# A change to a kernel

A Trainium2 kernel in Tile for eight cores. Each change is traced through the code before it is run; then its result is given, and at the end why.

## The inputs

From the reference program:

~~~python
kernel_name = 'mk_adaln_d1_jaxref_r4_a59ed6'
~~~

The reference program's inputs, by name, type and shape, before any split over the cores:

~~~text
L0_attn_x: bfloat16 [1, 2048, 1024]
L0_attn_A_log: bfloat16 [1024, 16]
L0_attn_D: bfloat16 [1024]
L0_attn_x_proj_w: bfloat16 [64, 1024]
L0_attn_dt_proj_w: bfloat16 [1024, 32]
L0_attn_dt_proj_b: bfloat16 [1024]
L0_ffn_gate_w: bfloat16 [2752, 1024]
L0_ffn_up_w: bfloat16 [2752, 1024]
L0_ffn_down_w: bfloat16 [1024, 2752]
L0_ffn_gate_a: bfloat16 [16, 1024]
L0_ffn_gate_b: bfloat16 [2752, 16]
L0_ffn_up_a: bfloat16 [16, 1024]
L0_ffn_up_b: bfloat16 [2752, 16]
L0_ffn_down_a: bfloat16 [16, 2752]
L0_ffn_down_b: bfloat16 [1024, 16]
L0_c: bfloat16 [1, 1024]
L0_wmod: bfloat16 [1024, 6144]
~~~

## The kernel

This version passes the check below.

~~~python
import concourse.bass as bass
import concourse.tile as tile
from concourse import mybir
from concourse.masks import make_identity
BF = mybir.dt.bfloat16
F32 = mybir.dt.float32
ALU = mybir.AluOpType
ACT = mybir.ActivationFunctionType
AX = mybir.AxisListType
GROUPS = [list(range(8))]
MESH = ("core_a", "core_b", "hbm")
D = 1024
NT = 2048
NS = 16
HO = 344
HS = [128, 128, 88]
EPS = 1e-5
CHUNKS = [512, 512, 512, 256, 256]
DVE_HC = (6, 7, 14, 15)
def input_shard_spec():
    return {
        "L0_attn_A_log": (MESH, None),
        "L0_attn_D": (MESH,),
        "L0_attn_dt_proj_w": (MESH, None),
        "L0_attn_dt_proj_b": (MESH,),
        "L0_ffn_gate_w": (MESH, None),
        "L0_ffn_up_w": (MESH, None),
        "L0_ffn_gate_b": (MESH, None),
        "L0_ffn_up_b": (MESH, None),
        "L0_ffn_down_w": (None, MESH),
        "L0_ffn_down_a": (None, MESH),
    }
def kernel(tc, ins, outs):
    nc = tc.nc
    pid = nc.partition_id()
    x = ins["L0_attn_x"]
    wmod = ins["L0_wmod"]
    out = outs[0]
    cst = tc.tile_pool(name="cst", bufs=1)
    scn = tc.tile_pool(name="scn", bufs=2)
    psp = tc.tile_pool(name="psp", bufs=1, space=bass.MemoryType.PSUM)
    with cst as cst, scn as scn, psp as psp:
        ident = cst.tile([128, 128], BF, name="ident")
        onec = cst.tile([128, 1], BF, name="onec")
        mhalf = cst.tile([128, 1], F32, name="mhalf")
        hn = cst.tile([128, NS, 512], BF, name="hn")
        hTo = cst.tile([128, NT], BF, name="hTo")
        xcol = cst.tile([128, 16, 128], BF, name="xcol")
        dt = cst.tile([128, NT], F32, name="dt")
        Aneg = cst.tile([128, NS], F32, name="Aneg")
        dtb = cst.tile([128, 1], F32, name="dtb")
        gao = cst.tile([128, 1], F32, name="gao")
        sbo = cst.tile([128, 1], F32, name="sbo")
        cbo = cst.tile([128, 1], F32, name="cbo")
        BT = cst.tile([128, 16, NS], BF, name="BT")
        dgD = cst.tile([128, 128], BF, name="dgD")
        Er = cst.tile([128, D], BF, name="Er")
        gT = cst.tile([128, 8, HO], BF, name="gT")
        uT = cst.tile([128, 8, HO], BF, name="uT")
        dT = cst.tile([128, 3, D], BF, name="dT")
        bc_dram = nc.dram_tensor("bc_dram", [16, 8, 256], BF)
        pro_cm = tc.tile_pool(name="pro", bufs=1)
        pro = pro_cm.__enter__()
        cT = pro.tile([128, 8], BF, name="cT")
        nc.sync.dma_start(out=cT[:], in_=ins["L0_c"][0, :].rearrange("(p k) -> p k", p=128))
        xn = pro.tile([128, 2, D], BF, name="xn")
        for a in range(2):
            nc.sync.dma_start(out=xn[:, a, :], in_=x[0, bass.ds(pid * 256 + 128 * a, 128), :])
        wm = pro.tile([128, 8, 256], BF, name="wm")
        nc.scalar.dma_start(out=wm[:], in_=wmod[:, bass.ds(pid * 256, 256)].rearrange("(p k) c -> p k c", p=128))
        wx = pro.tile([64, D], BF, name="wx")
        nc.sync.dma_start(out=wx[:], in_=ins["L0_attn_x_proj_w"][:, :])
        wg = pro.tile([128, 4, 8, 128], BF, name="wg")
        for j in range(1):
            nc.scalar.dma_start(out=wg[:, j], in_=wmod[:, bass.ds(pid * 128 + 2048 + 1024 * j, 128)].rearrange("(p k) c -> p k c", p=128))
        al = pro.tile([128, NS], BF, name="al")
        dd = pro.tile([128, 1], BF, name="dd")
        dw = pro.tile([128, 32], BF, name="dw")
        db_ = pro.tile([128, 1], BF, name="db_")
        nc.gpsimd.dma_start(out=dw[:], in_=ins["L0_attn_dt_proj_w"][:, :])
        nc.gpsimd.dma_start(out=db_[:], in_=ins["L0_attn_dt_proj_b"][:].rearrange("(p o) -> p o", o=1))
        nc.gpsimd.dma_start(out=al[:], in_=ins["L0_attn_A_log"][:, :])
        nc.gpsimd.dma_start(out=dd[:], in_=ins["L0_attn_D"][:].rearrange("(p o) -> p o", o=1))
        make_identity(nc, ident[:])
        nc.vector.memset(onec[:], 1.0 / 1024)
        nc.vector.memset(mhalf[:], -0.5)
        th = pro.tile([128, 8], F32, name="th")
        sc = pro.tile([128, 8], BF, name="sc")
        nc.scalar.activation(th[:], cT[:], ACT.Tanh, scale=0.5)
        nc.vector.tensor_scalar(th[:], th[:], 0.5, 0.5, ALU.mult, ALU.add)
        nc.vector.tensor_tensor(sc[:], th[:], cT[:], ALU.mult)
        mp = psp.tile([128, 2], F32, name="mp", tag="sm")
        for j in range(2):
            for k in range(8):
                nc.tensor.matmul(mp[:, j:j + 1], wm[:, k, 128 * j:128 * j + 128], sc[:, k:k + 1], start=(k == 0), stop=(k == 7))
        ms = pro.tile([128, 2], F32, name="ms")
        nc.vector.tensor_copy(ms[:], mp[:])
        mg = pro.tile([128, 8, 2], F32, name="mg")
        with tc.collective(replica_groups=GROUPS, shared_outs=[mg[:]], sems=1) as cc:
            inc = cc.remote_dma_broadcast_einops(mg[:], ms[:], remote_sem=cc.sems[0], repeat="R p f -> S p R f")
            cc.wait_inc(cc.sems[0], inc, acquire=[mg[:]])
        xh = pro.tile([128, 2, D], BF, name="xh")
        xhT = pro.tile([128, 8, 256], BF, name="xhT")
        for a in range(2):
            st = pro.tile([128, 2, 6], F32, name="st", tag="st", bufs=2)
            mv = pro.tile([128, 2], F32, name="mv", tag="mv", bufs=2)
            rs = pro.tile([128, 1], F32, name="rs", tag="rs", bufs=2)
            for q in range(2):
                nc.vector.bn_stats(st[:, q, :], xn[:, a, 512 * q:512 * q + 512])
            nc.vector.bn_aggr(mv[:], st[:])
            nc.vector.tensor_scalar(rs[:], mv[:, 1:2], EPS, None, ALU.add)
            nc.gpsimd.tensor_tensor(rs[:], rs[:], mhalf[:], ALU.pow)
            nc.vector.tensor_scalar(xh[:, a, :], xn[:, a, :], mv[:, 0:1], rs[:], ALU.subtract, ALU.mult)
        for k2 in range(4):
            hp = psp.tile([128, 2, 2, 128], BF, name="hp", tag="gu", bufs=3)
            for k in range(2):
                for a in range(2):
                    nc.tensor.transpose(hp[:, k, a, :], xh[:, a, 256 * k2 + 128 * k:256 * k2 + 128 * k + 128], ident[:])
            dst = xhT[:, 2 * k2:2 * k2 + 2, :]
            src = hp[:].rearrange("p k a t -> p k (a t)")
            if k2 % 2 == 0:
                nc.vector.tensor_copy(dst, src)
            else:
                nc.scalar.copy(dst, src)
        xhTo = pro.tile([128, 8, 256], BF, name="xhTo")
        with tc.collective(replica_groups=GROUPS, shared_outs=[xhTo[:]], sems=1, stream="a") as cc:
            inc = cc.remote_dma_broadcast_einops(xhTo[:], xhT[:], remote_sem=cc.sems[0], rearrange="R p S f -> S p R f")
            cc.wait_inc(cc.sems[0], inc, acquire=[xhTo[:]])
        wxT = pro.tile([128, 8, 64], BF, name="wxT")
        wxp = psp.tile([128, 8, 64], BF, name="wxp", tag="gu", bufs=3)
        for k in range(8):
            nc.tensor.transpose(wxp[:, k, :], wx[:, 128 * k:128 * k + 128], ident[0:64, 0:64])
        nc.scalar.copy(wxT[:], wxp[:])
        dwp = psp.tile([32, 128], BF, name="dwp", tag="gu", bufs=3)
        nc.tensor.transpose(dwp[:], dw[:], ident[:])
        dwT = pro.tile([32, 128], BF, name="dwT")
        nc.scalar.copy(dwT[:], dwp[:])
        nc.scalar.activation(Aneg[:], al[:], ACT.Exp)
        nc.gpsimd.tensor_scalar(Aneg[:], Aneg[:], -1.0, None, ALU.mult)
        nc.gpsimd.tensor_copy(dtb[:], db_[:])
        mall = mg[:].rearrange("p r j -> p (r j)")
        ca1 = pro.tile([128, 8], F32, name="ca1")
        sab = pro.tile([128, 8], BF, name="sab")
        nc.vector.tensor_scalar(ca1[:], mall[:, 8:16], 1.0, None, ALU.add)
        nc.vector.tensor_copy(sab[:], mall[:, 0:8])
        wxs = pro.tile([128, 8, 64], BF, name="wxs")
        nc.vector.tensor_tensor(wxs[:], wxT[:], ca1[:].rearrange("p k -> p k ()").to_broadcast([128, 8, 64]), ALU.mult)
        xb = psp.tile([64, 1], F32, name="xb", tag="sm")
        for k in range(8):
            nc.tensor.matmul(xb[:], wxT[:, k, :], sab[:, k:k + 1], start=(k == 0), stop=(k == 7))
        xbs = pro.tile([64, 1], F32, name="xbs")
        nc.vector.tensor_copy(xbs[:], xb[:])
        xpp = psp.tile([64, 256], F32, name="xpp", tag="gu", bufs=3)
        for k in range(8):
            nc.tensor.matmul(xpp[:], wxs[:, k, :], xhT[:, k, :], start=(k == 0), stop=(k == 7))
        xps = pro.tile([64, 256], BF, name="xps")
        nc.scalar.activation(xps[:], xpp[:], ACT.Identity, bias=xbs[:])
        xpd = pro.tile([48, 8, 256], BF, name="xpd")
        with tc.collective(replica_groups=GROUPS, shared_outs=[xpd[:], bc_dram[:]], sems=2, stream="b") as cc:
            inc = cc.remote_dma_broadcast_einops(xpd[:], xps[0:48, :], remote_sem=cc.sems[0], repeat="R p f -> S p R f")
            inc2 = cc.remote_dma_broadcast_einops(bc_dram[:], xps[48:64, :], remote_sem=cc.sems[1], repeat="R p f -> S p R f")
            cc.wait_inc(cc.sems[0], inc, acquire=[xpd[:]])
            cc.wait_inc(cc.sems[1], inc2, acquire=[bc_dram[:]])
        def clamp(dst, src, n, half):
            sg = pro.tile([128, 8], F32, name="sg", tag="sg", bufs=2)
            nc.vector.tensor_scalar(sg[:, :n], src, 0.0, None, ALU.is_ge)
            nc.vector.tensor_scalar(sg[:, :n], sg[:, :n], 2.0 * half, -1.0 * half, ALU.mult, ALU.add)
            ng = pro.tile([128, 8], F32, name="ng", tag="ng", bufs=2)
            nc.vector.tensor_scalar(ng[:, :n], src, -1.0, 0.25, ALU.mult, ALU.max)
            nc.vector.tensor_tensor(dst, src, ng[:, :n], ALU.max)
            nc.vector.tensor_tensor(dst, dst, sg[:, :n], ALU.mult)
        gp_ = psp.tile([128, 1], F32, name="gap", tag="sm")
        for k in range(8):
            nc.tensor.matmul(gp_[:], wg[:, 0, k, :], sc[:, k:k + 1], start=(k == 0), stop=(k == 7))
        gas = pro.tile([128, 1], F32, name="gas")
        nc.vector.tensor_copy(gas[:], gp_[:])
        clamp(gao[:], gas[:], 1, 1.0)
        gaD = pro.tile([128, 1], F32, name="gaD")
        nc.vector.tensor_tensor(gaD[:], gao[:], dd[:], ALU.mult)
        nc.vector.tensor_scalar(dgD[:], ident[:], gaD[:], None, ALU.mult)
        sao = pro.tile([128, 2], F32, name="sao")
        nc.vector.tensor_copy(sao[:, 0:1], mall[:, bass.ds(pid, 1)])
        nc.vector.tensor_scalar(sao[:, 1:2], mall[:, bass.ds(pid + 8, 1)], 1.0, None, ALU.add)
        xf = xhTo[:].rearrange("p r t -> p (r t)")
        for q in range(4):
            nc.vector.tensor_scalar(hTo[:, 512 * q:512 * q + 512], xf[:, 512 * q:512 * q + 512], sao[:, 1:2], sao[:, 0:1], ALU.mult, ALU.add)
        xd = xpd[:].rearrange("p r t -> p (r t)")
        for q in range(2):
            btp = psp.tile([128, 8, NS], BF, name="btp", tag="sm")
            for b in range(8):
                t_ = (8 * q + b) * 128
                nc.tensor.transpose(btp[:, b, :], xd[32:48, t_:t_ + 128], ident[32:48, 32:48])
            nc.vector.tensor_copy(BT[:, 8 * q:8 * q + 8, :], btp[:])
        for q in range(4):
            dp = psp.tile([128, 512], F32, name="dp", tag="gu", bufs=3)
            nc.tensor.matmul(dp[:], dwT[:], xd[0:32, 512 * q:512 * q + 512], start=True, stop=True)
            nc.scalar.activation(dt[:, 512 * q:512 * q + 512], dp[:], ACT.Softplus, bias=dtb[:])
        bcv = bc_dram[:].rearrange("k r t -> k (r t)")
        NCH = len(CHUNKS)
        T0 = [sum(CHUNKS[:c]) for c in range(NCH)]
        events = []
        state = {"ffn": None}
        def at(t, fn):
            events.append((t, len(events), fn))
        def run_until(t):
            while events:
                events.sort(key=lambda e: (e[0], e[1]))
                if events[0][0] > t:
                    return
                events.pop(0)[2]()
        us, uts, dgs, cts, ans, hcs, zs = {}, {}, {}, {}, {}, {}, {}
        def load_c(c, q):
            t0, T = T0[c], CHUNKS[c]
            ct = scn.tile([128, 4, 512], BF, name="Ct", tag="Ct", bufs=4)
            nc.sync.dma_start(out=ct[:, :, :T], in_=bcv[4 * q:4 * q + 4, t0:t0 + T].rearrange("n t -> () n t").to_broadcast([128, 4, T]))
            cts[c, q] = ct
        def make_u(c):
            t0, T = T0[c], CHUNKS[c]
            u = scn.tile([128, 512], BF, name="u", tag="u")
            nc.vector.scalar_tensor_tensor(u[:, :T], dt[:, t0:t0 + T], gao[:], hTo[:, t0:t0 + T], ALU.mult, ALU.mult)
            us[c] = u
        def make_ut(c):
            nb = CHUNKS[c] // 128
            utp = psp.tile([128, 4, 128], BF, name="utp", tag="sm")
            for b in range(nb):
                nc.tensor.transpose(utp[:, b, :], us[c][:, 128 * b:128 * b + 128], ident[:])
            ut = scn.tile([128, 4, 128], BF, name="ut", tag="ut")
            nc.scalar.copy(ut[:, :nb], utp[:, :nb])
            uts[c] = ut
        def make_dg(c, b):
            db = scn.tile([128, NS, 128], BF, name="db", tag="db", bufs=8)
            nc.gpsimd.affine_select(out=db[:], in_=BT[:, T0[c] // 128 + b, :].rearrange("p n -> p n ()").to_broadcast([128, NS, 128]), pattern=[[0, NS], [-1, 128]], base=0, channel_multiplier=1, compare_op=ALU.is_equal, fill=0.0)
            dgs[c, b] = db
        def exp_(c, n):
            t0, T = T0[c], CHUNKS[c]
            an = scn.tile([128, 512], F32, name="an", tag="an", bufs=5)
            nc.scalar.activation(an[:, :T], dt[:, t0:t0 + T], ACT.Exp, scale=Aneg[:, n:n + 1])
            ans[c, n] = an
        bps = {}
        def mul_b(c, n):
            nb = CHUNKS[c] // 128
            bp = psp.tile([128, 512], F32, name="bp", tag="b", bufs=3)
            for b in range(nb):
                nc.tensor.matmul(bp[:, 128 * b:128 * b + 128], uts[c][:, b, :], dgs[c, b][:, n, :], start=True, stop=True, skip_group_check=True)
            bps[c, n] = bp
        def scan_(c, n):
            T = CHUNKS[c]
            init = hn[:, n, CHUNKS[c - 1] - 1:CHUNKS[c - 1]] if c else 0.0
            nc.vector.tensor_tensor_scan(hn[:, n, :T], ans[c, n][:, :T], bps[c, n][:, :T], init, ALU.mult, ALU.add)
        def mul_c(c, n):
            T = CHUNKS[c]
            ct = cts[c, n // 4]
            if n in DVE_HC:
                if n % 2:
                    hc = scn.tile([128, 2, 512], BF, name="hcv", tag="hcv", bufs=2)
                    nc.vector.tensor_tensor(hc[:, :, :T], hn[:, n - 1:n + 1, :T], ct[:, n % 4 - 1:n % 4 + 1, :T], ALU.mult)
                    hcs[c, n - 1], hcs[c, n] = hc[:, 0, :T], hc[:, 1, :T]
            else:
                hc = scn.tile([128, 512], BF, name="hc", tag="hc", bufs=6)
                nc.gpsimd.tensor_tensor(hc[:, :T], hn[:, n, :T], ct[:, n % 4, :T], ALU.mult)
                hcs[c, n] = hc[:, :T]
        def sum_z(c, n):
            t0, T = T0[c], CHUNKS[c]
            nb = T // 128
            if n == 0:
                zs[c] = psp.tile([128, 512], F32, name="z", tag="z", bufs=1)
            z = zs[c]
            nc.tensor.matmul(z[:, :T], ident[:], hcs[c, n], start=(n == 0), stop=False, skip_group_check=True)
            if n == NS - 1:
                nc.tensor.matmul(z[:, :T], dgD[:], hTo[:, t0:t0 + T], start=False, stop=False, skip_group_check=True)
                for b in range(nb):
                    nc.tensor.matmul(z[:, 128 * b:128 * b + 128], xcol[:, t0 // 128 + b, :], ident[:], start=False, stop=(b == nb - 1), skip_group_check=True)
        def plan_ffn(c, now):
            ffn = state["ffn"]
            T = CHUNKS[c]
            t0 = T0[c]
            nb = T // 128
            f = T / 512
            z = zs[c]
            v = {}
            def stats():
                x1 = ffn.tile([128, 512], BF, name="x1", tag="x1", bufs=3)
                sq = ffn.tile([128, 512], BF, name="sq", tag="sq", bufs=1)
                nc.scalar.copy(x1[:, :T], z[:, :T])
                nc.scalar.activation(sq[:, :T], z[:, :T], ACT.Square)
                sp = psp.tile([128, 4, 2], F32, name="sp", tag="sm")
                for b in range(nb):
                    nc.tensor.matmul(sp[:, b, 0:1], x1[:, 128 * b:128 * b + 128], onec[:], start=True, stop=True, skip_group_check=True)
                    nc.tensor.matmul(sp[:, b, 1:2], sq[:, 128 * b:128 * b + 128], onec[:], start=True, stop=True, skip_group_check=True)
                v["x1"], v["sp"] = x1, sp
            def stats2():
                ss = ffn.tile([128, 4, 2], F32, name="ss", tag="ss", bufs=2)
                nc.vector.tensor_copy(ss[:, :nb], v["sp"][:, :nb])
                sg = ffn.tile([128, 64], F32, name="sg", tag="sg", bufs=2)
                sg = sg[:, :16 * nb].rearrange("p (r b f) -> p r b f", r=8, b=nb)
                with tc.collective(replica_groups=GROUPS, shared_outs=[sg], sems=1, stream="s") as cc:
                    inc = cc.remote_dma_broadcast_einops(sg, ss[:, :nb], remote_sem=cc.sems[0], repeat="R p b f -> S p R b f")
                    cc.wait_inc(cc.sems[0], inc, acquire=[sg])
                v["sg"] = sg
            def norm1():
                sr = ffn.tile([128, 4, 2], F32, name="sr", tag="sr", bufs=1)
                nc.vector.tensor_reduce(sr[:, :nb], v["sg"].rearrange("p r b f -> p b f r"), AX.X, ALU.add)
                m2 = ffn.tile([128, 4], F32, name="m2", tag="m2", bufs=1)
                nc.vector.tensor_tensor(m2[:, :nb], sr[:, :nb, 0], sr[:, :nb, 0], ALU.mult)
                rn = ffn.tile([128, 4], F32, name="rn", tag="rn", bufs=1)
                nc.vector.scalar_tensor_tensor(m2[:, :nb], sr[:, :nb, 1], EPS, m2[:, :nb], ALU.add, ALU.subtract)
                nc.gpsimd.tensor_tensor(rn[:, :nb], m2[:, :nb], mhalf[:].to_broadcast([128, nb]), ALU.pow)
                v["sr"], v["rn"] = sr, rn
            def norm2():
                sr, rn = v["sr"], v["rn"]
                rnb = ffn.tile([128, 2, 4], BF, name="rnb", tag="rnb", bufs=1)
                nc.vector.tensor_copy(rnb[:, 0, :nb], rn[:, :nb])
                nc.vector.scalar_tensor_tensor(rnb[:, 1, :nb], sr[:, :nb, 0], -1.0, rn[:, :nb], ALU.mult, ALU.mult)
                rb = psp.tile([128, 512], F32, name="rb", tag="gu", bufs=3)
                nb_ = psp.tile([128, 512], F32, name="nb", tag="gu", bufs=3)
                for j, ps in enumerate((rb, nb_)):
                    for b in range(nb):
                        nc.tensor.matmul(ps[:, 128 * b:128 * b + 128], rnb[:, j, b:b + 1].to_broadcast([128, 128]), ident[:], start=True, stop=True, skip_group_check=True)
                v["rb"], v["nb"] = rb, nb_
            def norm3():
                h2 = ffn.tile([128, 512], BF, name="h2", tag="h2", bufs=2)
                t1 = ffn.tile([128, 512], F32, name="t1", tag="t1", bufs=1)
                nc.vector.tensor_tensor(t1[:, :T], v["x1"][:, :T], v["rb"][:, :T], ALU.mult)
                nc.vector.tensor_tensor(t1[:, :T], t1[:, :T], v["nb"][:, :T], ALU.add)
                nc.scalar.activation(h2[:, :T], t1[:, :T], ACT.Identity, bias=sbo[:], scale=cbo[:])
                v["h2"] = h2
            def gather():
                ha = ffn.tile([128, 8 * 512], BF, name="ha", tag="ha", bufs=2)
                ha = ha[:, :8 * T].rearrange("p (r t) -> p r t", r=8)
                with tc.collective(replica_groups=GROUPS, shared_outs=[ha], sems=1, stream="h") as cc:
                    inc = cc.remote_dma_broadcast_einops(ha, v["h2"][:, :T], remote_sem=cc.sems[0], repeat="R p f -> S p R f")
                    cc.wait_inc(cc.sems[0], inc, acquire=[ha])
                v["ha"] = ha
                v["hid"] = ffn.tile([128, 3, 512], BF, name="hid", tag="hid", bufs=2)
            def mm(k3, W, key):
                m, c0 = HS[k3], 128 * k3
                ps = psp.tile([128, 512], F32, name="g" + key, tag="gu", bufs=3)
                for k in range(8):
                    nc.tensor.matmul(ps[:m, :T], W[:, k, c0:c0 + m], v["ha"][:, k, :], start=(k == 0), stop=(k == 7))
                v[key, k3] = ps
            def act_g(k3):
                m = HS[k3]
                tn = ffn.tile([128, 512], BF, name="tn", tag="tn", bufs=2)
                nc.scalar.activation(tn[:m, :T], v["g", k3][:m, :T], ACT.Tanh, scale=0.5)
                nc.vector.scalar_tensor_tensor(tn[:m, :T], tn[:m, :T], 1.0, v["g", k3][:m, :T], ALU.add, ALU.mult)
                v["t", k3] = tn
            def act_u(k3):
                m = HS[k3]
                uu = ffn.tile([128, 512], BF, name="uu", tag="uu", bufs=2)
                nc.scalar.copy(uu[:m, :T], v["u", k3][:m, :T])
                nc.vector.tensor_tensor(v["hid"][:m, k3, :T], v["t", k3][:m, :T], uu[:m, :T], ALU.mult)
            def down(b, hh):
                if b == 0 and hh == 0:
                    v["pt"] = ffn.tile([128, 4, D], BF, name="pt", tag="pt", bufs=2)
                dp = psp.tile([128, 512], F32, name="dpp", tag="gu", bufs=3)
                nc.tensor.matmul(dp[:], v["x1"][:, 128 * b:128 * b + 128], Er[:, 512 * hh:512 * hh + 512], start=True, stop=False)
                for k3 in range(3):
                    m = HS[k3]
                    nc.tensor.matmul(dp[:], v["hid"][:m, k3, 128 * b:128 * b + 128], dT[:m, k3, 512 * hh:512 * hh + 512], start=False, stop=(k3 == 2))
                v["d", b, hh] = dp
            def evac(b, hh):
                nc.scalar.copy(v["pt"][:, b, 512 * hh:512 * hh + 512], v["d", b, hh][:])
            def scatter():
                pt = v["pt"][:, :nb]
                ro = ffn.tile([16, 4, D], BF, name="ro", tag="ro", bufs=1)
                ro = ro[:, :nb]
                with tc.collective(replica_groups=GROUPS, shared_outs=[ro], shared_ins=[pt], sems=1, stream="r") as cc:
                    inc = cc.remote_dma_broadcast_einops(ro, pt, remote_sem=cc.sems[0], reduce="R (S i) b f -> S i b f", op=ALU.add)
                    cc.wait_inc(cc.sems[0], inc, acquire=[ro], acquire_for_writing=[pt])
                v["ro"] = ro
            def spread():
                og = ffn.tile([128, 4, D], BF, name="og", tag="og", bufs=1)
                og = og[:, :nb]
                with tc.collective(replica_groups=GROUPS, shared_outs=[og], sems=1, stream="o") as cc:
                    inc = cc.remote_dma_broadcast_einops(og, v["ro"], remote_sem=cc.sems[0], repeat="R i b f -> S (R i) b f")
                    cc.wait_inc(cc.sems[0], inc, acquire=[og])
                v["og"] = og
            def store():
                nc.sync.dma_start(out=out[0, t0:t0 + T, :].rearrange("(b p) d -> p b d", p=128), in_=v["og"])
            stats()
            at(now + 1.6, stats2)
            at(now + 5.0, norm1)
            at(now + 6.2, norm2)
            at(now + 7.2, norm3)
            at(now + 9.0, gather)
            t = max(now + 11.5 + 2.9 * f, state.get("pe", 0.0))
            q = 2.5 * f
            for k3 in range(3):
                at(t, lambda k3=k3: mm(k3, gT, "g"))
                at(t + q, lambda k3=k3: act_g(k3))
                at(t + q, lambda k3=k3: mm(k3, uT, "u"))
                at(t + 2 * q, lambda k3=k3: act_u(k3))
                t += 2 * q
            t += 1.2
            for b in range(nb):
                for hh in range(2):
                    at(t, lambda b=b, hh=hh: down(b, hh))
                    at(t + 1.3, lambda b=b, hh=hh: evac(b, hh))
                    t += 1.25
            state["pe"] = t
            t = max(t + 2.0, state.get("ro", 0.0))
            at(t, scatter)
            t += 2.5 + 5.8 * f
            t = max(t, state.get("og", 0.0))
            at(t, spread)
            state["ro"] = t + 0.1
            t += 2.0 + 2.9 * f
            at(t, store)
            state["og"] = t + 0.1
        p = {}
        def late_loads():
            p["raw"] = []
            p["la"] = []
            gub = p["gub"] = pro.tile([128, 2, 3, 16], BF, name="gub")
            for j, nm in enumerate(("gate", "up")):
                t = pro.tile([128, 3, D], BF, name="raw_" + nm)
                src = ins[f"L0_ffn_{nm}_w"]
                nc.sync.dma_start(out=t[:, 0:2], in_=src[0:256, :].rearrange("(k p) d -> p k d", p=128))
                nc.sync.dma_start(out=t[0:88, 2, :], in_=src[256:344, :])
                p["raw"].append(t)
                src = ins[f"L0_ffn_{nm}_b"]
                la = pro.tile([16, D], BF, name=f"la{j}")
                nc.sync.dma_start(out=gub[:, j, 0:2, :], in_=src[0:256, :].rearrange("(k p) r -> p k r", p=128))
                nc.sync.dma_start(out=gub[0:88, j, 2, :], in_=src[256:344, :])
                nc.sync.dma_start(out=la[:], in_=ins[f"L0_ffn_{nm}_a"][:, :])
                p["la"].append(la)
            for j in range(1, 4):
                nc.sync.dma_start(out=wg[:, j], in_=wmod[:, bass.ds(pid * 128 + 2048 + 1024 * j, 128)].rearrange("(p k) c -> p k c", p=128))
            rawd = p["rawd"] = pro.tile([128, 8, HO], BF, name="rawd")
            nc.sync.dma_start(out=rawd[:], in_=ins["L0_ffn_down_w"][:, :].rearrange("(k p) h -> p k h", p=128))
            lda = p["lda"] = pro.tile([16, HO], BF, name="lda")
            nc.sync.dma_start(out=lda[:], in_=ins["L0_ffn_down_a"][:, :])
            ldb = p["ldb"] = pro.tile([128, 8, 16], BF, name="ldb")
            nc.sync.dma_start(out=ldb[:], in_=ins["L0_ffn_down_b"][:, :].rearrange("(k p) r -> p k r", p=128))
            nc.sync.dma_start(out=xcol[:], in_=x[0, :, bass.ds(pid * 128, 128)].rearrange("(b p) d -> p b d", p=128))
        def lora_t():
            gbT = p["gbT"] = pro.tile([16, 2, HO], BF, name="gbT")
            bp = psp.tile([16, 2, 3, 128], BF, name="bpp", tag="sm")
            for j in range(2):
                for k in range(3):
                    m = HS[k]
                    nc.tensor.transpose(bp[:, j, k, :m], p["gub"][:m, j, k, :], ident[:m, :m])
            for j in range(2):
                nc.scalar.copy(gbT[:, j, :], bp[:, j].rearrange("p k t -> p (k t)")[:, :HO])
        def w_in(j, k):
            wp = psp.tile([128, 512], F32, name="wp", tag="gu", bufs=3)
            nc.tensor.matmul(wp[:, :HO], p["la"][j][:, 128 * k:128 * k + 128], p["gbT"][:, j, :], start=True, stop=False, skip_group_check=True)
            for h in range(3):
                m = HS[h]
                nc.tensor.matmul(wp[:, 128 * h:128 * h + m], p["raw"][j][:m, h, 128 * k:128 * k + 128], ident[:m, :m], start=False, stop=(h == 2), skip_group_check=True)
            p["w", j, k] = wp
        def w_in2(j, k):
            nc.scalar.copy((gT, uT)[j][:, k, :], p["w", j, k][:, :HO])
        def late_mod():
            lp = psp.tile([128, 3], F32, name="lp", tag="sm")
            for j in range(3):
                for k in range(8):
                    nc.tensor.matmul(lp[:, j:j + 1], wg[:, j + 1, k, :], sc[:, k:k + 1], start=(k == 0), stop=(k == 7))
            p["lp"] = lp
        def late_mod2():
            lms = pro.tile([128, 3], F32, name="lms")
            nc.vector.tensor_copy(lms[:], p["lp"][:])
            nc.vector.tensor_copy(sbo[:], lms[:, 0:1])
            nc.vector.tensor_scalar(cbo[:], lms[:, 1:2], 1.0, None, ALU.add)
            gbo = pro.tile([128, 1], F32, name="gbo")
            clamp(gbo[:], lms[:, 2:3], 1, 0.5)
            gba = p["gba"] = pro.tile([128, 8, 1], F32, name="gba")
            with tc.collective(replica_groups=GROUPS, shared_outs=[gba[:]], sems=1, stream="c") as cc:
                inc = cc.remote_dma_broadcast_einops(gba[:], gbo[:], remote_sem=cc.sems[0], repeat="R p f -> S p R f")
                cc.wait_inc(cc.sems[0], inc, acquire=[gba[:]])
        def late_mod3():
            dgb = p["dgb"] = pro.tile([128, 8, 128], BF, name="dgb")
            for k in range(8):
                nc.vector.tensor_scalar(dgb[:, k, :], ident[:], p["gba"][:, k, :], None, ALU.mult)
            dbT = p["dbT"] = pro.tile([16, 8, 128], BF, name="dbT")
            for q in range(2):
                dbp = psp.tile([16, 4, 128], F32, name="dbp", tag="gu", bufs=3)
                for k in range(4):
                    nc.tensor.matmul(dbp[:, k, :], p["ldb"][:, 4 * q + k, :], dgb[:, 4 * q + k, :], start=True, stop=True, skip_group_check=True)
                nc.scalar.copy(dbT[:, 4 * q:4 * q + 4, :], dbp[:])
        def w_out(h, q):
            m = HS[h]
            wp = psp.tile([128, 512], F32, name="wp2", tag="gu", bufs=3)
            nc.tensor.matmul(wp[:m, :], p["lda"][:, 128 * h:128 * h + m], p["dbT"][:, 4 * q:4 * q + 4, :].rearrange("p k t -> p (k t)"), start=True, stop=False, skip_group_check=True)
            for k in range(4):
                nc.tensor.matmul(wp[:m, 128 * k:128 * k + 128], p["rawd"][:, 4 * q + k, 128 * h:128 * h + m], p["dgb"][:, 4 * q + k, :], start=False, stop=(k == 3), skip_group_check=True)
            p["wd", h, q] = wp
        def w_out2(h, q):
            m = HS[h]
            nc.scalar.copy(dT[:m, h, 512 * q:512 * q + 512], p["wd", h, q][:m, :])
        def plan_prep():
            late_loads()
            at(12.0, lora_t)
            t = 12.6
            for j in range(2):
                for k in range(8):
                    at(t, lambda j=j, k=k: w_in(j, k))
                    at(t + 1.2, lambda j=j, k=k: w_in2(j, k))
                    t += 0.75
            at(18.0, late_mod)
            at(19.0, late_mod2)
            at(24.0, late_mod3)
            t = 25.5
            for h in range(3):
                for q in range(2):
                    at(t, lambda h=h, q=q: w_out(h, q))
                    at(t + 1.2, lambda h=h, q=q: w_out2(h, q))
                    t += 0.8
        with tc.manual_schedule():
            nc.gpsimd.memset(Er[:], 0.0)
            nc.gpsimd.tensor_copy(Er[:, bass.ds(pid * 128, 128)], ident[:])
            make_u(0)
            make_ut(0)
            for b in range(CHUNKS[0] // 128):
                make_dg(0, b)
            for q in range(4):
                load_c(0, q)
            plan_prep()
            steps = [(c, n) for c in range(NCH) for n in range(NS)]
            for g in range(3):
                exp_(*steps[g])
            mul_b(*steps[0])
            mul_b(*steps[1])
            LAG = 3
            now = 0.0
            zdone = 0
            def flush_z(upto):
                nonlocal zdone
                while zdone < upto:
                    c, n = steps[zdone]
                    sum_z(c, n)
                    zdone += 1
                    if n == NS - 1:
                        if state["ffn"] is None:
                            run_until(31.0)
                            pro_cm.__exit__(None, None, None)
                            ffn_cm = tc.tile_pool(name="ffn", bufs=1, reuse_waits="tile")
                            state["cm"], state["ffn"] = ffn_cm, ffn_cm.__enter__()
                        plan_ffn(c, now)
            for g, (c, n) in enumerate(steps):
                d = 1.6 * CHUNKS[c] / 512
                run_until(now)
                if c + 1 < NCH:
                    nbn = CHUNKS[c + 1] // 128
                    if n == 4:
                        make_u(c + 1)
                    if n == 6:
                        make_ut(c + 1)
                    if n in (3, 6, 9, 12) and (n - 3) // 3 < nbn:
                        make_dg(c + 1, (n - 3) // 3)
                    if n % 4 == 2:
                        load_c(c + 1, n // 4)
                if g + 3 < len(steps):
                    exp_(*steps[g + 3])
                tail = n in (0, 1) and c > 0
                flush_z(g + 1 - LAG if n >= LAG or c == 0 else (16 * c if n >= 1 else 16 * c - 2))
                scan_(c, n)
                if g + 2 < len(steps):
                    mul_b(*steps[g + 2])
                mul_c(c, n)
                now += d
            flush_z(len(steps))
            run_until(1e9)
            state["cm"].__exit__(None, None, None)
~~~

## The check

Each version is built for the chip and then run in the instruction-level simulator with its race detector on. The run must end, and the outputs must be finite and agree with the reference within bounds. A version can fail by a data race, a semaphore race, a deadlock, NaN or inf, wrong values, a read of memory that it has not written, or a refusal by the build. The simulator fills memory that was never written with NaN and refuses most reads of bytes that still belong to an earlier tile. Tile gives a tile its slot at its first write; tiles of one tag take their slots in the order in which the code first writes them, while other ready work may be reordered; a deadlock over slots is found when the kernel is built.

## Change 1, to the kernel above

~~~diff
--- before.py
+++ after.py
@@ -19,6 +19,7 @@
 DVE_HC = (6, 7, 14, 15)
 def input_shard_spec():
     return {
+        "L0_attn_x": (None, MESH, None),
         "L0_attn_A_log": (MESH, None),
         "L0_attn_D": (MESH,),
         "L0_attn_dt_proj_w": (MESH, None),
@@ -45,7 +46,7 @@
         mhalf = cst.tile([128, 1], F32, name="mhalf")
         hn = cst.tile([128, NS, 512], BF, name="hn")
         hTo = cst.tile([128, NT], BF, name="hTo")
-        xcol = cst.tile([128, 16, 128], BF, name="xcol")
+        xTo = cst.tile([128, 8, 256], BF, name="xTo")
         dt = cst.tile([128, NT], F32, name="dt")
         Aneg = cst.tile([128, NS], F32, name="Aneg")
         dtb = cst.tile([128, 1], F32, name="dtb")
@@ -54,33 +55,40 @@
         cbo = cst.tile([128, 1], F32, name="cbo")
         BT = cst.tile([128, 16, NS], BF, name="BT")
         dgD = cst.tile([128, 128], BF, name="dgD")
-        Er = cst.tile([128, D], BF, name="Er")
         gT = cst.tile([128, 8, HO], BF, name="gT")
         uT = cst.tile([128, 8, HO], BF, name="uT")
         dT = cst.tile([128, 3, D], BF, name="dT")
         bc_dram = nc.dram_tensor("bc_dram", [16, 8, 256], BF)
         pro_cm = tc.tile_pool(name="pro", bufs=1)
         pro = pro_cm.__enter__()
-        cT = pro.tile([128, 8], BF, name="cT")
-        nc.sync.dma_start(out=cT[:], in_=ins["L0_c"][0, :].rearrange("(p k) -> p k", p=128))
         xn = pro.tile([128, 2, D], BF, name="xn")
         for a in range(2):
-            nc.sync.dma_start(out=xn[:, a, :], in_=x[0, bass.ds(pid * 256 + 128 * a, 128), :])
+            nc.sync.dma_start(out=xn[:, a, :], in_=x[0, 128 * a:128 * a + 128, :])
+        cT = pro.tile([128, 8], BF, name="cT")
+        nc.scalar.dma_start(out=cT[:], in_=ins["L0_c"][0, :].rearrange("(p k) -> p k", p=128))
         wm = pro.tile([128, 8, 256], BF, name="wm")
         nc.scalar.dma_start(out=wm[:], in_=wmod[:, bass.ds(pid * 256, 256)].rearrange("(p k) c -> p k c", p=128))
         wx = pro.tile([64, D], BF, name="wx")
         nc.sync.dma_start(out=wx[:], in_=ins["L0_attn_x_proj_w"][:, :])
-        wg = pro.tile([128, 4, 8, 128], BF, name="wg")
-        for j in range(1):
-            nc.scalar.dma_start(out=wg[:, j], in_=wmod[:, bass.ds(pid * 128 + 2048 + 1024 * j, 128)].rearrange("(p k) c -> p k c", p=128))
         al = pro.tile([128, NS], BF, name="al")
         dd = pro.tile([128, 1], BF, name="dd")
         dw = pro.tile([128, 32], BF, name="dw")
         db_ = pro.tile([128, 1], BF, name="db_")
-        nc.gpsimd.dma_start(out=dw[:], in_=ins["L0_attn_dt_proj_w"][:, :])
-        nc.gpsimd.dma_start(out=db_[:], in_=ins["L0_attn_dt_proj_b"][:].rearrange("(p o) -> p o", o=1))
-        nc.gpsimd.dma_start(out=al[:], in_=ins["L0_attn_A_log"][:, :])
-        nc.gpsimd.dma_start(out=dd[:], in_=ins["L0_attn_D"][:].rearrange("(p o) -> p o", o=1))
+        nc.sync.dma_start(out=dw[:], in_=ins["L0_attn_dt_proj_w"][:, :])
+        nc.sync.dma_start(out=db_[:], in_=ins["L0_attn_dt_proj_b"][:].rearrange("(p o) -> p o", o=1))
+        nc.sync.dma_start(out=al[:], in_=ins["L0_attn_A_log"][:, :])
+        nc.sync.dma_start(out=dd[:], in_=ins["L0_attn_D"][:].rearrange("(p o) -> p o", o=1))
+        wg = pro.tile([128, 4, 8, 128], BF, name="wg")
+        nc.sync.dma_start(out=wg[:, 0], in_=wmod[:, bass.ds(pid * 128 + 2048, 128)].rearrange("(p k) c -> p k c", p=128))
+        p = {"raw": [], "la": []}
+        p["gub"] = pro.tile([128, 2, 3, 16], BF, name="gub")
+        for j, nm in enumerate(("gate", "up")):
+            src = ins[f"L0_ffn_{nm}_b"]
+            la = pro.tile([16, D], BF, name=f"la{j}")
+            nc.sync.dma_start(out=p["gub"][:, j, 0:2, :], in_=src[0:256, :].rearrange("(k p) r -> p k r", p=128))
+            nc.sync.dma_start(out=p["gub"][0:88, j, 2, :], in_=src[256:344, :])
+            nc.sync.dma_start(out=la[:], in_=ins[f"L0_ffn_{nm}_a"][:, :])
+            p["la"].append(la)
         make_identity(nc, ident[:])
         nc.vector.memset(onec[:], 1.0 / 1024)
         nc.vector.memset(mhalf[:], -0.5)
@@ -95,6 +103,14 @@
                 nc.tensor.matmul(mp[:, j:j + 1], wm[:, k, 128 * j:128 * j + 128], sc[:, k:k + 1], start=(k == 0), stop=(k == 7))
         ms = pro.tile([128, 2], F32, name="ms")
         nc.vector.tensor_copy(ms[:], mp[:])
+        for j, nm in enumerate(("gate", "up")):
+            t = pro.tile([128, 3, D], BF, name="raw_" + nm)
+            nc.gpsimd.tensor_copy(t[0:1, 0, 0:1], ms[0:1, 0:1])
+            nc.gpsimd.tensor_copy(t[0:1, 2, 0:1], ms[0:1, 0:1])
+            src = ins[f"L0_ffn_{nm}_w"]
+            nc.sync.dma_start(out=t[:, 0:2], in_=src[0:256, :].rearrange("(k p) d -> p k d", p=128))
+            nc.sync.dma_start(out=t[0:88, 2, :], in_=src[256:344, :])
+            p["raw"].append(t)
         mg = pro.tile([128, 8, 2], F32, name="mg")
         with tc.collective(replica_groups=GROUPS, shared_outs=[mg[:]], sems=1) as cc:
             inc = cc.remote_dma_broadcast_einops(mg[:], ms[:], remote_sem=cc.sems[0], repeat="R p f -> S p R f")
@@ -155,6 +171,8 @@
             nc.tensor.matmul(xpp[:], wxs[:, k, :], xhT[:, k, :], start=(k == 0), stop=(k == 7))
         xps = pro.tile([64, 256], BF, name="xps")
         nc.scalar.activation(xps[:], xpp[:], ACT.Identity, bias=xbs[:])
+        spw = pro.tile([128, 1], F32, name="spw")
+        nc.scalar.activation(spw[0:64, :], xps[:, 0:1], ACT.Softplus)
         xpd = pro.tile([48, 8, 256], BF, name="xpd")
         with tc.collective(replica_groups=GROUPS, shared_outs=[xpd[:], bc_dram[:]], sems=2, stream="b") as cc:
             inc = cc.remote_dma_broadcast_einops(xpd[:], xps[0:48, :], remote_sem=cc.sems[0], repeat="R p f -> S p R f")
@@ -191,10 +209,44 @@
                 t_ = (8 * q + b) * 128
                 nc.tensor.transpose(btp[:, b, :], xd[32:48, t_:t_ + 128], ident[32:48, 32:48])
             nc.vector.tensor_copy(BT[:, 8 * q:8 * q + 8, :], btp[:])
-        for q in range(4):
+        def softplus(q):
             dp = psp.tile([128, 512], F32, name="dp", tag="gu", bufs=3)
             nc.tensor.matmul(dp[:], dwT[:], xd[0:32, 512 * q:512 * q + 512], start=True, stop=True)
             nc.scalar.activation(dt[:, 512 * q:512 * q + 512], dp[:], ACT.Softplus, bias=dtb[:])
+        softplus(0)
+        xTp = pro.tile([128, 8, 256], BF, name="xTp")
+        for k2 in range(4):
+            hp = psp.tile([128, 2, 2, 128], BF, name="hp2", tag="gu", bufs=3)
+            for k in range(2):
+                for a in range(2):
+                    nc.tensor.transpose(hp[:, k, a, :], xn[:, a, 256 * k2 + 128 * k:256 * k2 + 128 * k + 128], ident[:])
+            nc.vector.tensor_copy(xTp[:, 2 * k2:2 * k2 + 2, :], hp[:].rearrange("p k a t -> p k (a t)"))
+        with tc.collective(replica_groups=GROUPS, shared_outs=[xTo[:]], sems=1, stream="a") as cc:
+            inc = cc.remote_dma_broadcast_einops(xTo[:], xTp[:], remote_sem=cc.sems[0], rearrange="R p S f -> S p R f")
+            cc.wait_inc(cc.sems[0], inc, acquire=[xTo[:]])
+        def lora_t():
+            gbT = p["gbT"] = pro.tile([16, 2, HO], BF, name="gbT")
+            bp = psp.tile([16, 2, 3, 128], BF, name="bpp", tag="sm")
+            for j in range(2):
+                for k in range(3):
+                    m = HS[k]
+                    nc.tensor.transpose(bp[:, j, k, :m], p["gub"][:m, j, k, :], ident[:m, :m])
+            for j in range(2):
+                nc.scalar.copy(gbT[:, j, :], bp[:, j].rearrange("p k t -> p (k t)")[:, :HO])
+        def w_in(j, k):
+            wp = psp.tile([128, 512], F32, name="wp", tag="gu", bufs=3)
+            nc.tensor.matmul(wp[:, :HO], p["la"][j][:, 128 * k:128 * k + 128], p["gbT"][:, j, :], start=True, stop=False, skip_group_check=True)
+            for h in range(3):
+                m = HS[h]
+                nc.tensor.matmul(wp[:, 128 * h:128 * h + m], p["raw"][j][:m, h, 128 * k:128 * k + 128], ident[:m, :m], start=False, stop=(h == 2), skip_group_check=True)
+            p["w", j, k] = wp
+        def w_in2(j, k):
+            (nc.vector.tensor_copy if k % 2 else nc.scalar.copy)((gT, uT)[j][:, k, :], p["w", j, k][:, :HO])
+        lora_t()
+        for j in range(2):
+            for k in range(8):
+                w_in(j, k)
+                w_in2(j, k)
         bcv = bc_dram[:].rearrange("k r t -> k (r t)")
         NCH = len(CHUNKS)
         T0 = [sum(CHUNKS[:c]) for c in range(NCH)]
@@ -228,6 +280,13 @@
             nc.scalar.copy(ut[:, :nb], utp[:, :nb])
             uts[c] = ut
         def make_dg(c, b):
+            if b == "all":
+                for b in range(CHUNKS[c] // 128):
+                    dgs[c, b] = scn.tile([128, NS, 128], BF, name="db", tag="db", bufs=8)
+                for q in range(4):
+                    for b in range(CHUNKS[c] // 128):
+                        nc.gpsimd.affine_select(out=dgs[c, b][:, 4 * q:4 * q + 4, :], in_=BT[:, T0[c] // 128 + b, 4 * q:4 * q + 4].rearrange("p n -> p n ()").to_broadcast([128, 4, 128]), pattern=[[0, 4], [-1, 128]], base=0, channel_multiplier=1, compare_op=ALU.is_equal, fill=0.0)
+                return
             db = scn.tile([128, NS, 128], BF, name="db", tag="db", bufs=8)
             nc.gpsimd.affine_select(out=db[:], in_=BT[:, T0[c] // 128 + b, :].rearrange("p n -> p n ()").to_broadcast([128, NS, 128]), pattern=[[0, NS], [-1, 128]], base=0, channel_multiplier=1, compare_op=ALU.is_equal, fill=0.0)
             dgs[c, b] = db
@@ -268,8 +327,7 @@
             nc.tensor.matmul(z[:, :T], ident[:], hcs[c, n], start=(n == 0), stop=False, skip_group_check=True)
             if n == NS - 1:
                 nc.tensor.matmul(z[:, :T], dgD[:], hTo[:, t0:t0 + T], start=False, stop=False, skip_group_check=True)
-                for b in range(nb):
-                    nc.tensor.matmul(z[:, 128 * b:128 * b + 128], xcol[:, t0 // 128 + b, :], ident[:], start=False, stop=(b == nb - 1), skip_group_check=True)
+                nc.tensor.matmul(z[:, :T], ident[:], xTo[:].rearrange("p r t -> p (r t)")[:, t0:t0 + T], start=False, stop=True, skip_group_check=True)
         def plan_ffn(c, now):
             ffn = state["ffn"]
             T = CHUNKS[c]
@@ -353,13 +411,18 @@
                 if b == 0 and hh == 0:
                     v["pt"] = ffn.tile([128, 4, D], BF, name="pt", tag="pt", bufs=2)
                 dp = psp.tile([128, 512], F32, name="dpp", tag="gu", bufs=3)
-                nc.tensor.matmul(dp[:], v["x1"][:, 128 * b:128 * b + 128], Er[:, 512 * hh:512 * hh + 512], start=True, stop=False)
                 for k3 in range(3):
                     m = HS[k3]
-                    nc.tensor.matmul(dp[:], v["hid"][:m, k3, 128 * b:128 * b + 128], dT[:m, k3, 512 * hh:512 * hh + 512], start=False, stop=(k3 == 2))
+                    nc.tensor.matmul(dp[:], v["hid"][:m, k3, 128 * b:128 * b + 128], dT[:m, k3, 512 * hh:512 * hh + 512], start=(k3 == 0), stop=(k3 == 2))
                 v["d", b, hh] = dp
             def evac(b, hh):
                 nc.scalar.copy(v["pt"][:, b, 512 * hh:512 * hh + 512], v["d", b, hh][:])
+            def resid():
+                xp_ = psp.tile([128, 4, 128], BF, name="xr", tag="sm")
+                for b in range(nb):
+                    nc.tensor.transpose(xp_[:, b, :], v["x1"][:, 128 * b:128 * b + 128], ident[:])
+                own = v["pt"][:, :nb, bass.ds(pid * 128, 128)]
+                nc.vector.tensor_tensor(own, own, xp_[:, :nb], ALU.add)
             def scatter():
                 pt = v["pt"][:, :nb]
                 ro = ffn.tile([16, 4, D], BF, name="ro", tag="ro", bufs=1)
@@ -384,7 +447,7 @@
             at(now + 7.2, norm3)
             at(now + 9.0, gather)
             t = max(now + 11.5 + 2.9 * f, state.get("pe", 0.0))
-            q = 2.5 * f
+            q = 2.9 * f
             for k3 in range(3):
                 at(t, lambda k3=k3: mm(k3, gT, "g"))
                 at(t + q, lambda k3=k3: act_g(k3))
@@ -395,9 +458,10 @@
             for b in range(nb):
                 for hh in range(2):
                     at(t, lambda b=b, hh=hh: down(b, hh))
-                    at(t + 1.3, lambda b=b, hh=hh: evac(b, hh))
-                    t += 1.25
+                    at(t + 1.2, lambda b=b, hh=hh: evac(b, hh))
+                    t += 1.1
             state["pe"] = t
+            at(t + 0.5, resid)
             t = max(t + 2.0, state.get("ro", 0.0))
             at(t, scatter)
             t += 2.5 + 5.8 * f
@@ -407,23 +471,7 @@
             t += 2.0 + 2.9 * f
             at(t, store)
             state["og"] = t + 0.1
-        p = {}
         def late_loads():
-            p["raw"] = []
-            p["la"] = []
-            gub = p["gub"] = pro.tile([128, 2, 3, 16], BF, name="gub")
-            for j, nm in enumerate(("gate", "up")):
-                t = pro.tile([128, 3, D], BF, name="raw_" + nm)
-                src = ins[f"L0_ffn_{nm}_w"]
-                nc.sync.dma_start(out=t[:, 0:2], in_=src[0:256, :].rearrange("(k p) d -> p k d", p=128))
-                nc.sync.dma_start(out=t[0:88, 2, :], in_=src[256:344, :])
-                p["raw"].append(t)
-                src = ins[f"L0_ffn_{nm}_b"]
-                la = pro.tile([16, D], BF, name=f"la{j}")
-                nc.sync.dma_start(out=gub[:, j, 0:2, :], in_=src[0:256, :].rearrange("(k p) r -> p k r", p=128))
-                nc.sync.dma_start(out=gub[0:88, j, 2, :], in_=src[256:344, :])
-                nc.sync.dma_start(out=la[:], in_=ins[f"L0_ffn_{nm}_a"][:, :])
-                p["la"].append(la)
             for j in range(1, 4):
                 nc.sync.dma_start(out=wg[:, j], in_=wmod[:, bass.ds(pid * 128 + 2048 + 1024 * j, 128)].rearrange("(p k) c -> p k c", p=128))
             rawd = p["rawd"] = pro.tile([128, 8, HO], BF, name="rawd")
@@ -432,25 +480,6 @@
             nc.sync.dma_start(out=lda[:], in_=ins["L0_ffn_down_a"][:, :])
             ldb = p["ldb"] = pro.tile([128, 8, 16], BF, name="ldb")
             nc.sync.dma_start(out=ldb[:], in_=ins["L0_ffn_down_b"][:, :].rearrange("(k p) r -> p k r", p=128))
-            nc.sync.dma_start(out=xcol[:], in_=x[0, :, bass.ds(pid * 128, 128)].rearrange("(b p) d -> p b d", p=128))
-        def lora_t():
-            gbT = p["gbT"] = pro.tile([16, 2, HO], BF, name="gbT")
-            bp = psp.tile([16, 2, 3, 128], BF, name="bpp", tag="sm")
-            for j in range(2):
-                for k in range(3):
-                    m = HS[k]
-                    nc.tensor.transpose(bp[:, j, k, :m], p["gub"][:m, j, k, :], ident[:m, :m])
-            for j in range(2):
-                nc.scalar.copy(gbT[:, j, :], bp[:, j].rearrange("p k t -> p (k t)")[:, :HO])
-        def w_in(j, k):
-            wp = psp.tile([128, 512], F32, name="wp", tag="gu", bufs=3)
-            nc.tensor.matmul(wp[:, :HO], p["la"][j][:, 128 * k:128 * k + 128], p["gbT"][:, j, :], start=True, stop=False, skip_group_check=True)
-            for h in range(3):
-                m = HS[h]
-                nc.tensor.matmul(wp[:, 128 * h:128 * h + m], p["raw"][j][:m, h, 128 * k:128 * k + 128], ident[:m, :m], start=False, stop=(h == 2), skip_group_check=True)
-            p["w", j, k] = wp
-        def w_in2(j, k):
-            nc.scalar.copy((gT, uT)[j][:, k, :], p["w", j, k][:, :HO])
         def late_mod():
             lp = psp.tile([128, 3], F32, name="lp", tag="sm")
             for j in range(3):
@@ -490,29 +519,21 @@
             nc.scalar.copy(dT[:m, h, 512 * q:512 * q + 512], p["wd", h, q][:m, :])
         def plan_prep():
             late_loads()
-            at(12.0, lora_t)
-            t = 12.6
-            for j in range(2):
-                for k in range(8):
-                    at(t, lambda j=j, k=k: w_in(j, k))
-                    at(t + 1.2, lambda j=j, k=k: w_in2(j, k))
-                    t += 0.75
-            at(18.0, late_mod)
-            at(19.0, late_mod2)
-            at(24.0, late_mod3)
-            t = 25.5
+            for q in range(1, 4):
+                at(7.0, lambda q=q: softplus(q))
+            at(12.0, late_mod)
+            at(12.5, late_mod2)
+            at(16.5, late_mod3)
+            t = 17.5
             for h in range(3):
                 for q in range(2):
                     at(t, lambda h=h, q=q: w_out(h, q))
                     at(t + 1.2, lambda h=h, q=q: w_out2(h, q))
                     t += 0.8
         with tc.manual_schedule():
-            nc.gpsimd.memset(Er[:], 0.0)
-            nc.gpsimd.tensor_copy(Er[:, bass.ds(pid * 128, 128)], ident[:])
             make_u(0)
             make_ut(0)
-            for b in range(CHUNKS[0] // 128):
-                make_dg(0, b)
+            make_dg(0, "all")
             for q in range(4):
                 load_c(0, q)
             plan_prep()
@@ -532,13 +553,13 @@
                     zdone += 1
                     if n == NS - 1:
                         if state["ffn"] is None:
-                            run_until(31.0)
+                            run_until(23.0)
                             pro_cm.__exit__(None, None, None)
                             ffn_cm = tc.tile_pool(name="ffn", bufs=1, reuse_waits="tile")
                             state["cm"], state["ffn"] = ffn_cm, ffn_cm.__enter__()
                         plan_ffn(c, now)
             for g, (c, n) in enumerate(steps):
-                d = 1.6 * CHUNKS[c] / 512
+                d = (1.25 if c == 0 else 1.75) * CHUNKS[c] / 512
                 run_until(now)
                 if c + 1 < NCH:
                     nbn = CHUNKS[c + 1] // 128
~~~

### Trace

1. Hunks in order.
 - Input spec: `"L0_attn_x": (None, MESH, None)` gives each core 256 rows of x.
 - `cst`: `xcol` becomes `xTo` [128, 8, 256] BF, and `Er` goes.
 - Prologue loads: `xn` reads local rows, `cT` moves to the scalar queue, the four small loads move from gpsimd to sync, and `gub` and `la` load early.
 - After `ms`: `raw_gate` and `raw_up` get two one-element gpsimd writes each, then their loads.
 - `spw`: a small Softplus activation.
 - dt loop: split into `softplus(q)`, with only `softplus(0)` called there. `xTp`, `hp2` (tag gu), an `xTo` collective on stream "a", and the moved `lora_t`/`w_in`/`w_in2` follow.
 - `make_dg(c, "all")`: four n-groups per block.
 - `sum_z`: one matmul from `xTo` instead of `xcol` blocks.
 - `down` loses the `Er` matmul; `resid` is added (tag sm, slice of `pt`).
 - FFN offsets: q = 2.9f, and down steps of 1.1.
 - `late_loads` is shortened. `plan_prep` puts `softplus(1..3)` at 7.0 and moves the late-mod and w_out times.
 - `run_until(31.0)` becomes 23.0, and the factor in d becomes 1.25 for c = 0 and 1.75 otherwise.

2. Sharded x. With 256 local rows, `x[0, 128 * a:128 * a + 128, :]` covers rows 0-127 and 128-255. Does any full-length read of x remain? The old `xcol` load is deleted in `late_loads`, and `x` occurs nowhere else. Closed.

3. `xTo` layout. `xTp[:, k, t]` holds column chunk k of x transposed, with 256 local tokens. `rearrange="R p S f -> S p R f"` sends chunk S to core S, so `xTo[p, r, t]` is own column p at token 256r + t. The flattened view `[:, t0:t0 + T]` then has the shape of `z[:, :T]`, and an identity lhsT passes it through unchanged. The old `xcol[...]` with `ident` as moving operand gave the same transpose. `stop=True` sits on this last matmul. `xTo` is in `cst` and has no earlier owner, so an early remote write meets no other data. Closed by `acquire=[xTo[:]]` for the local read.

4. Raw weight loads. The gpsimd copies write `t[0:1, 0, 0:1]` and `t[0:1, 2, 0:1]`; the DMAs into `t[:, 0:2]` and `t[0:88, 2, :]` overwrite both elements, and Tile orders that write-after-write through the tile's accesses. Is row 88-127 of block 2 read? `w_in` uses `[:m, h, ...]` with m = 88 for h = 2. Closed. `gub` is handled the same way by `[:m, j, k, :]`.

5. `spw` reads `xps[:, 0:1]` on 64 partitions, which the previous activation wrote, and writes 64 partitions that nothing reads. `lora_t` fills 128 + 128 + 88 = 344 columns of each `bp[:, j]`, exactly `[:HO]`. `w_in` takes `gu` slots, and each `w_in2` frees its slot before the fourth allocation needs it. Closed.

6. `make_dg(0, "all")`. Four `db` tiles (bufs=8) are first written in order b = 0..3 during q = 0. Each affine_select covers [128, 4, 128] with pattern [[0, 4], [-1, 128]] and keeps p == j. Four passes fill all NS = 16. Closed.

7. `down` and `resid`. The first matmul of the group is now k3 = 0 with `start=(k3 == 0)`, so the group still opens with a start. `resid` transposes `x1` (BF) into `xr`: 4 x 128 x 2 = 1024 bytes, within one bank. The add has one PSUM input and two SBUF operands (`own` read and written), which agrees with the Trainium skill's PSUM page allowing VectorE at most one tensor input from PSUM. The last `evac` is queued at (t - 1.1) + 1.2 = t + 0.1 and `resid` at t + 0.5, before `scatter` at t + 2.0 or later. Closed.

8. `pro` lifetime. The last w_out is at 17.5 + 5 x 0.8 = 21.5 and its `w_out2` at 22.7, below `run_until(23.0)`, so every `pro` user is emitted before the pool exits. `late_mod3` at 16.5 precedes w_out at 17.5. Closed.

9. Deferred softplus. `dt` has one writer, `nc.scalar.activation(dt[:, 512 * q:512 * q + 512], dp[:], ACT.Softplus, bias=dtb[:])`. Before the manual schedule only q = 0 runs, filling columns 0-511. For q = 1..3 the call is `at(7.0, lambda q=q: softplus(q))`. Which reads of columns 512 and above exist, and at what `now` are they emitted?
 - `exp_(*steps[g + 3])` reaches c = 1 at g = 13, where now = 13 x 1.25 = 16.25. That is after 7.0.
 - `make_u(c + 1)` is called at n == 4 and reads `dt[:, t0:t0 + T]` with t0 = 512, T = 512.

10. Running the loop by hand, with d = 1.25 in chunk 0:
 - g = 0, now 0.0: `run_until(0.0)` emits nothing dated 7.0.
 - g = 1, 2, 3: now 1.25, 2.5, 3.75; nothing dated 7.0.
 - g = 4, n = 4: now = 5.0. `if events[0][0] > t: return` leaves softplus queued. Then `make_u(1)` is emitted.
 - g = 5: now 6.25, still queued.
 - g = 6: now 7.5, and `softplus(1)`, `(2)`, `(3)` are emitted at last.
 Can another `run_until` come earlier? `run_until(23.0)` needs n == NS - 1 inside `flush_z`, reached only after all 16 steps of chunk 0, and `run_until(1e9)` is at the end. Neither comes before g = 4.

11. Consequence. At g = 4, `scalar_tensor_tensor(u[:, :T], dt[:, 512:1024], gao[:], hTo[:, 512:1024], ...)` is traced with no prior writer of those `dt` columns. Could dependency tracking make it wait for the later softplus? A later write to bytes already read is a write-after-read, so softplus waits for `make_u`, not the other way round. This code is also under `tc.manual_schedule()`, so emission order is not meant to move. `dt` is in `cst`, the first pool opened, so no earlier tile filled the bytes: they are never-written and hold the simulator's NaN. `make_ut(1)` at g = 6 would then carry that into `uts[1]`, the b matmuls and the scan.

12. Is the unchanged d or n == 4 the cause? With the old code all four softplus ran before the schedule, so n = 4 was harmless. `make_u(2)` and later come at now >= 20 and read written columns. Only chunk 1 is hit, on all cores and every schedule.

13. Weighing. Steps 2 to 8 close. Step 10 gives a certain fault, independent of timing: the read of `dt[:, 512:1024]` at g = 4 precedes its only write, emitted at g = 6. It is first met as a read of memory never written; NaN in `u` and the outputs is what follows from it. The forecast is a failure by that read.

Verdict before the run: it reads memory that it has not written, or goes out of bounds (chance of passing: 3 in 100).

### Result

The version deadlocked.

~~~text
concourse.bass_interp.DeadlockException: Deadlock detected!
Tile an_1911 (needed by I-1912, InstActivation from kernel.py::296) is waiting for a slot of tag 'an' (without tag= or offset=, a tile's tag is its name) of pool 'scn' (bufs=5); all of that tag's slots are held by an_1821, an_1835, an_1866, an_1887, an_1897.
Tile xr_1874 (needed by I-1875, InstMatmult from kernel.py::423) is waiting for a slot of tag 'sm' of pool 'psp' (bufs=1); all of that tag's slots are held by sp_1845.
If the tiles on a line above must be live at the same time, raise bufs= for their tag or give some of them another tag.
Core 0, ins I-1876, InstMatmult from kernel.py::423 deadlocked waiting for instruction I-1875, InstMatmult from kernel.py::423 to start in instruction I-1876
Core 0, ins I-1877, InstMatmult from kernel.py::423 deadlocked waiting for instruction I-1876, InstMatmult from kernel.py::423 to start in instruction I-1877
Core 0, ins I-1879, InstTensorTensor from kernel.py::425 deadlocked waiting for instruction I-1877, InstMatmult from kernel.py::423 to complete in instruction I-1879
Core 0, ins I-1879, InstTensorTensor from kernel.py::425 deadlocked waiting for instruction I-1878, InstMatmult from kernel.py::423 to complete in instruction I-1879
Core 0, ins I-1879, InstTensorTensor from kernel.py::425 deadlocked waiting for instruction I-1876, Inst
~~~

## Trying a fix

The message says that `xr_1874` waits for the one `sm` slot, held by `sp_1845`. Chunk 1 plans at 49.75: its FFN starts at 64.15, its downs end at 91.55, `resid` is dated 92.05. Chunk 3 runs `stats` at 90.875 and dates `stats2` 92.475, so VectorE meets the residual add (I-1879) before the copy that frees `sp`; `an_1911` likely waits behind it. The added `tag="sm"` for `xr` set this off. The repair gives `xr` another slot; `sm` 1, `gu` 3, `b` 3 and `z` 1 fill eight banks, so `xr` goes to `gu`, robust against dates. Steps 9 to 11 found a second fault, not yet reached: softplus dated 7.0 follows `make_u(1)` at 5.0; it needs a date below 5.0.

~~~diff
--- before.py
+++ after.py
@@ -419,5 +419,5 @@
                 nc.scalar.copy(v["pt"][:, b, 512 * hh:512 * hh + 512], v["d", b, hh][:])
             def resid():
-                xp_ = psp.tile([128, 4, 128], BF, name="xr", tag="sm")
+                xp_ = psp.tile([128, 4, 128], BF, name="xr", tag="gu", bufs=3)
                 for b in range(nb):
                     nc.tensor.transpose(xp_[:, b, :], v["x1"][:, 128 * b:128 * b + 128], ident[:])
@@ -521,5 +521,5 @@
             late_loads()
             for q in range(1, 4):
-                at(7.0, lambda q=q: softplus(q))
+                at(3.0, lambda q=q: softplus(q))
             at(12.0, late_mod)
             at(12.5, late_mod2)
~~~

At each `resid` date (64.05, 92.05, 119.45, 133.75 and the last) at most one `gu` tile, the next chunk's first gate product, is still live, so `xr` finds a slot and no cycle closes. The bank total stays eight. The softplus calls come out at g = 3, before `make_u(1)` at g = 4, when no other event uses `gu`. The remaining risk is a race or wrong values that the build deadlock hid, in the early loads or the new collective; it looks modest. Chance of passing: 82 in 100.

The patched version passed the check.

The run confirms that both edits together pass; neither was tested alone, and the patched version was not run on a chip. The patch cures the fault and keeps the change. "robust against dates" is too strong: `gu` has other holders placed by date. "it needs a date below 5.0" is false: `run_until(now)` precedes `make_u` and also emits events dated 5.0. It gives up a free `gu` slot during `resid` and the later softplus date.

## Why change 1 failed

The rule, from the message and the code: a tile cannot get a slot when all slots of its tag are held (here the one of `sm`) and each holder's last use waits, by its place on its engine or through other waits, for an instruction that waits for the asker. Here the asker is `xr` of chunk 1, the holder is `sp` of chunk 3, and the copy in `stats2` stands on VectorE behind the add in `resid`. The older kernel had no `resid` to ask there. The second rule: in straight code such as this kernel's, a write traced after a read of the same bytes cannot feed it, under `tc.manual_schedule()` or not; the older kernel filled all of `dt` before the schedule.

On a chip. The build stops while the instructions are being ordered, so no program exists and nothing reaches a chip.

The trace in hindsight. Step 7 went wrong. It sized `xr` ("1024 bytes, within one bank"), checked `resid` against its own chunk's `evac`, and closed. It assumed the "sm" slot was free and never listed that tag's other holders, although step 1 had noted "tag sm".

Steps 9 to 11 recount correctly that `dt[:, 512:1024]` is read before its write. What the simulator would make of it was not run. The patched version lacks this: `at(3.0, ...)` emits the softplus at now = 3.75.

Step 13 says that steps 2 to 8 close, which is false for step 7. It ranked the `dt` read first, which is false: slot deadlocks are found when the kernel is built, before any simulated read. Step 12's "Only chunk 1 is hit" covers the `dt` read only. Step 12 also calls d unchanged, which is false: the change took its factor from 1.6 to 1.25 in chunk 0 and to 1.75 after it, as step 1 had listed.

To carry over. When a change adds a tile to a tag in a hand-dated schedule, list each other holder's first write and last use across all chunks. Where they hold every slot at the new request, check that at least one of those last uses does not wait, by its place on its engine or through other waits, for an instruction that waits for the new tile. When a change gives a write a later date, check that it is still emitted before each read it must feed.
